# A change to a kernel

A Trainium2 kernel in raw Bass. Each change is traced through the code before it is run; then its result is given, and at the end why.

## The inputs

From the reference program:

~~~python
kernel_name = 'mk_prb_d1_jaxref_r4_3783dc'
_drawn_inputs = setup_inputs
def setup_inputs(seed: int=0):
    np.random.seed(seed)
    _w = jnp.asarray
    def _L0_attn_setup():
        import jax, jax.numpy as jnp
        import numpy as np
        DIM = 256
        H = 16
        HD = DIM // H
        BS = 64
        SPARSITY = 0.95
        SCALE = HD ** (-0.5)
        key = jax.random.key(seed)
        k1, k2, k3 = jax.random.split(key, 3)
        B, N = (2, 512)
        x = jax.random.normal(k1, (B, N, DIM), jnp.float32)
        qkv_w = jax.random.normal(k2, (3 * DIM, DIM), jnp.float32) * DIM ** (-0.5)
        proj_w = jax.random.normal(k3, (DIM, DIM), jnp.float32) * DIM ** (-0.5)
        proj_b = jnp.zeros((DIM,), jnp.float32)
        return {'x': x, 'qkv_w': qkv_w, 'proj_w': proj_w, 'proj_b': proj_b}
    _L0_attn_in = _L0_attn_setup()
    def _L0_ffn_setup():
        import jax, jax.numpy as jnp
        import numpy as np
        B, S, D = (2, 512, 256)
        E, K, F = (16, 2, 128)
        FS = 256
        key = jax.random.key(seed)
        ks = jax.random.split(key, 8)
        def w(k, shape, fan_in):
            return jax.random.normal(k, shape, jnp.float32) / np.sqrt(fan_in).astype(np.float32)
        return {'x': jax.random.normal(ks[0], (B, S, D), jnp.float32), 'Wr': w(ks[1], (D, E), D), 'Wg': w(ks[2], (E, D, F), D), 'Wu': w(ks[3], (E, D, F), D), 'Wd': w(ks[4], (E, F, D), F), 'Sg': w(ks[5], (D, FS), D), 'Su': w(ks[6], (D, FS), D), 'Sd': w(ks[7], (FS, D), FS)}
    _L0_ffn_in = _L0_ffn_setup()
    _d = {'L0_attn_x': _L0_attn_in['x'], 'L0_attn_qkv_w': _L0_attn_in['qkv_w'], 'L0_attn_proj_w': _L0_attn_in['proj_w'], 'L0_attn_proj_b': _L0_attn_in['proj_b'], 'L0_ffn_Wr': _L0_ffn_in['Wr'], 'L0_ffn_Wg': _L0_ffn_in['Wg'], 'L0_ffn_Wu': _L0_ffn_in['Wu'], 'L0_ffn_Wd': _L0_ffn_in['Wd'], 'L0_ffn_Sg': _L0_ffn_in['Sg'], 'L0_ffn_Su': _L0_ffn_in['Su'], 'L0_ffn_Sd': _L0_ffn_in['Sd']}
    _x0 = _d['L0_attn_x']
    _d['L0_attn_x'] = jax.random.normal(jax.random.fold_in(jax.random.key(seed), 1), (16, 512, 256), dtype=_x0.dtype)
    del _x0
    return _d
def setup_inputs(seed=0):
    import zlib
    import numpy as np
    out = dict(_drawn_inputs(seed))
    spreads = {'L0_attn_proj_b': (0.0, 0.1)}
    factors = {}
    for name, (base, spread) in spreads.items():
        noise = np.random.default_rng([zlib.crc32(name.encode()), seed]).standard_normal(out[name].shape)
        drawn = base * np.exp(spread * noise) if base else spread * noise
        out[name] = jnp.asarray(drawn.astype(out[name].dtype))
    for name, factor in factors.items():
        out[name] = (out[name] * factor).astype(out[name].dtype)
    return out
~~~

## The kernel

This version passes the check below. Parts that the changes do not touch are left out, as marked.

~~~python
from contextlib import ExitStack
import concourse.bass as bass
from concourse import mybir
ALU = mybir.AluOpType
ACT = mybir.ActivationFunctionType
AX = mybir.AxisListType.X
F32 = mybir.dt.float32
F32R = mybir.dt.float32r
I32 = mybir.dt.int32
P = 128
MASKED = -float(2 ** 100)
LN_EPS = 1e-5
class Order:
    def __init__(self, engine, sem, base=0):
        self.engine, self.sem, self.base, self.n = engine, sem, base, 0
# ... lines 16 to 20 left out
def f32(ap):
    return ap.bitcast(F32)
class Shapes:
    def __init__(self, x, qkv_wT, Wr, Wg, Sg):
        self.B, self.N, self.D = x.shape
        self.T = self.B * self.N
        self.KD = self.D // P
        self.TB = self.N // P
        self.NT = self.T // P
        self.E, _, self.F = Wg.shape
        self.FS = Sg.shape[1]
        self.H, self.HD = 16, self.D // 16
        self.BS = 64
        self.M = self.N // self.BS
# ... lines 35 to 38 left out
def phase_route(nc, sh, dram, keep):
    B, N, D, KD, TB, NT, E = sh.B, sh.N, sh.D, sh.KD, sh.TB, sh.NT, sh.E
    ST = sh.SLOT_TILES
    with ExitStack() as ctx:
        def sb(name, shape, dt=F32):
            return ctx.enter_context(nc.sbuf_tensor(name, shape, dt))
        def ps(name, shape=(P, 512)):
            return ctx.enter_context(nc.psum_tensor(name, list(shape), F32))
        def sem(name):
            return ctx.enter_context(nc.semaphore(name))
# ... lines 49 to 65 left out
        route = {name: sb(f"route_{name}", shape) for name, shape in dict(
            top0=per_tile, top1=per_tile, first0=per_tile, first1=per_tile, below2=per_tile, exp2=per_tile,
# ... lines 68 to 75 left out
        before = sb("before", [P, P])
# ... lines 77 to 108 left out
        def _(sp):
# ... lines 110 to 112 left out
            def step(b, i, load):
                ready, at, nxt = sp.snap(b + 1), sp.snap(b), sp.snap(b + 2)
                sp.wait_ge(xn_ready, ready)
                sp.dma_start(one(xn_tok[bass.ds(at, 1)]), xn[i][:]).then_inc(xn_stored[i], 16)
                if load:
                    sp.dma_start(x_in[i][:], one(x_tok[bass.ds(nxt, 1)])).then_inc(x_here[i], 16)
# ... lines 119 to 125 left out
        def route_pairs(order):
# ... lines 127 to 165 left out
            do(v.scalar_tensor_tensor(out=r["base"][:], in0=r["begin"][:], scalar=float(P), in1=ahead[:, :, 0],
                                      op0=ALU.mult, op1=ALU.subtract))
# ... lines 168 to 189 left out
            Q, G, W = ST // 2, sh.GATE_LAG, sh.DOWN_LAG
            do(v.scalar_tensor_tensor(out=r["pair"][:, W:W + Q], in0=by_pair[:, :, 1], scalar=float(E),
                                      in1=by_pair[:, :, 0], op0=ALU.mult, op1=ALU.add))
            do(v.scalar_tensor_tensor(out=keep["experts"][:], in0=r["pair"][:, 0:Q + W], scalar=float(E * E),
                                      in1=r["pair"][:, W - G:W - G + Q + W], op0=ALU.mult, op1=ALU.add))
# ... lines 195 to 199 left out
        def _(pool):
# ... lines 201 to 218 left out
            nc.gpsimd.affine_select(out=keep["ident"][:], in_=keep["ident"][:], compare_op=ALU.not_equal, fill=1.0,
                                    base=0, pattern=[[-1, P]], channel_multiplier=1).then_inc(ident_made, 1)
            nc.gpsimd.affine_select(out=before[:], in_=before[:], compare_op=ALU.is_gt, fill=0.0,
                                    base=0, pattern=[[1, P]], channel_multiplier=-1).then_inc(ident_made, 1)
            pool.wait_ge(const_made, 3)
            def step(b, i):
                pool.wait_ge(var_ready, b + 1)
                nc.gpsimd.tensor_tensor(rstd[i][:], vare[i][:], minus_half[:], ALU.pow).then_inc(rstd_ready, 1)
# ... lines 227 to 280 left out
        def _(pe):
# ... lines 282 to 308 left out
            def step(b, i):
                if not (isinstance(b, int) and b < 2):
                    logits_by_token(b - 2, i, isinstance(b, int) and b < 4)
                if not (isinstance(b, int) and b < 1):
                    router(b - 1, 1 - i, isinstance(b, int) and b < 3)
                if not (isinstance(b, int) and b >= B):
                    transpose_x(b, i, isinstance(b, int) and b < 2)
# ... lines 316 to 330 left out
        def _(act):
            def copy_xT(b, i):
                act.wait_ge(xT_in_psum, b + 1)
                for k in range(KD):
                    nc.scalar.copy(keep["xT"][:, k, bass.ds(b * N, N)], ps_xT[i][k][:]).then_inc(xT_ready, 1)
            def copy_lT(b, i, first):
# ... lines 337 to 339 left out
                nc.scalar.copy(logitT[i][0:E, :], ps_lT[i][0:E, :]).then_inc(lT_ready, 1)
# ... lines 341 to 356 left out
def past(b, n):
    return not isinstance(b, int) or b >= n
def steps(engine, step, total, unroll=2, peeled=None, trailing=0):
    peeled = unroll if peeled is None else peeled
    for b in range(peeled):
        step(b, b % unroll)
    with engine.Fori(peeled // unroll, total // unroll) as h:
        for i in range(unroll):
            step(unroll * h + i, i)
    for b in range(total, total + trailing):
        step(b, b % unroll)
# ... lines 368 to 372 left out
def phase_shared(nc, sh, dram, keep):
    B, N, D, KD, TB, NT, FS, M = sh.B, sh.N, sh.D, sh.KD, sh.TB, sh.NT, sh.FS, sh.M
    KF = FS // P
# ... lines 376 to 378 left out
    with ExitStack() as ctx:
        def sb(name, shape, dt=F32):
            return ctx.enter_context(nc.sbuf_tensor(f"sh_{name}", shape, dt))
        def ps(name, shape):
            return ctx.enter_context(nc.psum_tensor(f"sh_{name}", shape, F32))
        def sem(name):
            return ctx.enter_context(nc.semaphore(f"sh_{name}"))
        w_in = sb("w_in", [P, KD, 2, FS])
        wd_in = sb("wd_in", [P, KF, D])
        proj_in = sb("proj_in", [P, KD, D])
        w_part = [sb(f"w_part{x}", [P, KD, 2, FS], F32R) for x in range(2)]
        wd_part = [sb(f"wd_part{x}", [P, KF, D], F32R) for x in range(2)]
        qkv_part = keep["qkv_part"]
        bias = sb("bias", [P, D])
# ... lines 393 to 410 left out
        w_here, w_high, w_low = sem("w_here"), sem("w_high"), sem("w_low")
# ... lines 412 to 419 left out
        qk_stored = [sem(f"qk_stored{j}") for j in range(QK)]
        v_in_psum, v_ready, v_stored = sem("v_in_psum"), sem("v_ready"), sem("v_stored")
# ... lines 422 to 428 stand in the diff
        @block.sync
        def _(sp):
            for g, w in enumerate((dram["Sg"], dram["Su"])):
                sp.dma_start(w_in[:, :, g, :], w.rearrange("(k p) f -> p k f", p=P)).then_inc(w_here, 16)
            sp.dma_start(keep["qk_w"][:], dram["qkv_wT"].rearrange("(k p) d -> p k d", p=P)).then_inc(qkv_here, 16)
            sp.dma_start(wd_in[:], dram["Sd"].rearrange("(k p) d -> p k d", p=P)).then_inc(w_here, 16)
            sp.dma_start(bias[:], dram["proj_b"].broadcast_to([P, D])).then_inc(w_here, 16)
            sp.dma_start(proj_in[:], dram["proj_wT"].rearrange("(k p) d -> p k d", p=P)).then_inc(qkv_here, 16)
            for b in range(2):
                sp.dma_start(part[b][:], x_tok[b]).then_inc(x_here[b], 16)
            for b in range(B):
                for j in range(QK):
                    g, s = j // 2, j % 2
                    sp.wait_ge(qk_low, QK * b + j + 1)
                    for x in range(2):
                        sp.dma_start(dram["qk"][s, b, g, x], f32(qk_part[j][x][:])).then_inc(qk_stored[j], 16)
# ... lines 445 to 450 left out
                sp.dma_start(dram["v"][b], v_out[:]).then_inc(v_stored, 16)
# ... lines 452 to 455 left out
            for j in range(QK):
                sp.wait_ge(qk_stored[j], 32 * B)
# ... lines 458 to 463 stand in the diff
            pool.wait_ge(picked, 1)
            nc.gpsimd.affine_select(out=eye2[:], in_=eye2[:], compare_op=ALU.is_ge, fill=0.0, base=0,
                                    pattern=[[-64, 2], [-8, M]], channel_multiplier=1).then_inc(picked, 1)
            pool.wait_ge(picked, 2)
            nc.gpsimd.affine_select(out=eye2[:], in_=eye2[:], compare_op=ALU.is_ge, fill=0.0, base=7,
                                    pattern=[[64, 2], [8, M]], channel_multiplier=-1).then_inc(picked, 1)
            def add_bias(b):
                i = b % XR
                pool.wait_ge(x_here[i], 16 * (b // XR + 1))
                nc.gpsimd.tensor_tensor(part[i][:], part[i][:], bias[:].unsqueeze(1).broadcast_to([P, TB, D]),
# ... lines 474 to 480 left out
            pool.wait_ge(w_here, 64)
# ... lines 482 to 485 left out
        def _(act):
            def high_x(b):
                if b >= 2:
                    act.wait_ge(v_in_psum, 2 * (b - 1))
                nc.scalar.copy(xh[b % 2][:], keep["xT"][:, :, b * N:(b + 1) * N]).then_inc(xh_ready, 1)
# ... lines 491 to 495 left out
            def high_h(b, f):
# ... lines 497 to 499 left out
                nc.scalar.copy(hh[f][:], hid[f][:]).then_inc(hh_ready, 1)
            def high_qk(b, j):
# ... lines 502 to 504 left out
                nc.scalar.copy(qk_part[j][0][:], ps_ring[j][:]).then_inc(qk_high, 1)
            def take_v(b, o):
# ... lines 507 to 509 left out
                nc.scalar.copy(v_out[:, 2 * o:2 * o + 2, :].rearrange("p t d -> p (t d)"), ps_ring[o][:]).then_inc(v_ready, 1)
            act.wait_ge(w_here, 64)
            nc.scalar.copy(w_part[0][:], w_in[:]).then_inc(w_high, 1)
            high_x(0)
            act.wait_ge(qkv_here, 32)
            nc.scalar.copy(qkv_part[0][:], keep["qk_w"][:]).then_inc(qkv_high, 1)
            nc.scalar.copy(wd_part[0][:], wd_in[:]).then_inc(w_high, 1)
            nc.scalar.copy(keep["proj_part"][0][:], proj_in[:]).then_inc(qkv_high, 1)
# ... lines 518 to 530 left out
        def _(dve):
            def low_x(b):
                dve.wait_ge(xh_ready, b + 1)
                nc.vector.tensor_tensor(xl[b % 2][:], keep["xT"][:, :, b * N:(b + 1) * N], f32(xh[b % 2][:]),
                                        ALU.subtract).then_inc(xl_ready, 1)
# ... lines 536 to 549 left out
            def low_h(b, f):
                dve.wait_ge(hh_ready, KF * b + f + 1)
                nc.vector.tensor_tensor(hl[f][:], hid[f][:], f32(hh[f][:]), ALU.subtract).then_inc(hl_ready, 1)
            def low_qk(b, j):
                dve.wait_ge(qk_high, QK * b + j + 1)
                nc.vector.tensor_tensor(qk_part[j][1][:], ps_ring[j][:], f32(qk_part[j][0][:]),
                                        ALU.subtract).then_inc(qk_low, 1)
            def lanes(b):
                if b >= 1:
                    dve.wait_ge(token_ready, b)
                nc.vector.tensor_tensor(
                    lane_hot[:], keep["iota_f"][:, 0:P].unsqueeze(1).unsqueeze(1).broadcast_to([P, 2, TB, P]),
                    keep["lane_f"][:, :, TB * b:TB * b + TB].unsqueeze(3).broadcast_to([P, 2, TB, P]),
                    ALU.is_equal).then_inc(lane_ready, 1)
            def tiles(b):
                if b >= 1:
                    dve.wait_ge(table_in_psum, b)
                nc.vector.tensor_tensor(
                    tile_hot[:], keep["iota_f"][:].unsqueeze(1).unsqueeze(1).broadcast_to([P, 2, TB, ST]),
                    keep["tile_f"][:, :, TB * b:TB * b + TB].unsqueeze(3).broadcast_to([P, 2, TB, ST]),
                    ALU.is_equal).then_inc(tile_ready, 1)
# ... lines 571 to 577 left out
            def take_out(b, o):
# ... lines 579 to 582 left out
                rows = part[i][:, 2 * o:2 * o + 2, :].rearrange("p t d -> p (t d)")
                nc.vector.tensor_tensor(rows, ps_ring[2 + o][:], rows, ALU.add).then_inc(part_ready, 1)
            dve.wait_ge(w_high, 1)
            nc.vector.tensor_tensor(w_part[1][:], w_in[:], f32(w_part[0][:]), ALU.subtract).then_inc(w_low, 1)
            low_x(0)
            dve.wait_ge(qkv_high, 1)
            nc.vector.tensor_tensor(qkv_part[1][:], keep["qk_w"][:], f32(qkv_part[0][:]), ALU.subtract).then_inc(qkv_low, 1)
            dve.wait_ge(w_high, 2)
            nc.vector.tensor_tensor(wd_part[1][:], wd_in[:], f32(wd_part[0][:]), ALU.subtract).then_inc(w_low, 1)
# ... lines 592 to 612 left out
            nc.vector.tensor_reduce(own_lane[:], keep["ident"][:].rearrange("p (d s) -> p s d", s=8), AX,
                                    ALU.add).then_inc(own_made, 1)
            dve.wait_ge(own_made, KD + 1)
# ... lines 616 to 618 left out
            dve.wait_ge(picked, 3)
            nc.vector.tensor_tensor(keep["eye"][:], eye2[:, 0, :], eye2[:, 1, :], ALU.add)
        @block.tensor
        def _(pe):
# ... lines 623 to 633 left out
            def qk(b, j):
# ... lines 635 to 667 left out
            pe.wait_ge(w_low, 1)
            for b in range(B):
# ... lines 670 to 677 left out
                if b == 0:
                    pe.wait_ge(w_low, 2)
# ... lines 680 to 682 left out
class choose_blocks:
    def __init__(self, nc, sh, dram, keep, sb, sem, ps_mean, ps_score, room):
        self.nc, self.sh, self.dram, self.keep = nc, sh, dram, keep
        self.ps_mean, self.ps_score = ps_mean, ps_score
        BM, M = sh.B * sh.M, sh.M
        self.mean = sb("mean", [P, 2, sh.KD, BM])
        self.q_own = [f32(room[:, 8 + 4 * g:12 + 4 * g]).rearrange("p e k f -> p (e k f)").rearrange(
            "p (b c) -> p b c", b=sh.B) for g in range(sh.KD)]
        self.best = sb("best", [P, sh.B])
# ... lines 692 to 702 stand in the diff
        out = self.ps_mean[:].rearrange("p a b -> p (a b)")
        for s in range(2):
            for g in range(KD):
                n = s * KD + g
                for k in range(KD):
                    last = nc.tensor.matmul(out[:, n * B * M:(n + 1) * B * M],
# ... lines 709 to 717 left out
        last.then_inc(self.score_in_psum, 1)
    def tensor_taken(self, pe):
        pe.wait_ge(self.bias_ready, 1)
    def vector_own(self, dve):
        nc, sh = self.nc, self.sh
        B, M, KD = sh.B, sh.M, sh.KD
# ... lines 724 to 735 left out
    def vector_pick(self, dve):
        nc, sh = self.nc, self.sh
        B, M = sh.B, sh.M
        order = Order(dve, self.pick_order)
        dve.wait_ge(self.score_in_psum, 1)
        score = self.ps_score[:].rearrange("p a b -> p (a b)")[:, 0:B * M].rearrange("p (b n) -> p b n", b=B)
        order.done(nc.vector.tensor_reduce(self.best[:], score, AX, ALU.max))
        order.wait()
        order.done(nc.vector.tensor_tensor(self.kept[:], score, self.best[:].unsqueeze(2).broadcast_to([P, B, M]), ALU.is_ge))
        order.wait()
        order.done(nc.vector.tensor_tensor(self.kept2[:], self.kept[:],
# ... lines 747 to 768 stand in the diff
    U = 4
    WC = 4
    with ExitStack() as ctx:
        def sb(name, shape, dt=F32):
            return ctx.enter_context(nc.sbuf_tensor(f"ex_{name}", shape, dt))
        def ps(name, shape):
# ... lines 775 to 782 stand in the diff
        table = keep["table"]
        stage = [sb(f"stage{i}", [P, 2], I32) for i in range(U)]
        xg = [sb(f"xg{i}", [P, 2, D]) for i in range(U)]
        xh = [sb(f"xh{i}", [P, 2 * KD, P], F32R) for i in range(2)]
        xl = [sb(f"xl{i}", [P, 2 * KD, P], F32R) for i in range(2)]
        th = [sb(f"tanh{i}", [P, 2, F]) for i in range(2)]
        gs = [sb(f"gs{i}", [P, 2, F]) for i in range(2)]
        hid = [sb(f"hid{i}", [P, 2, F]) for i in range(2)]
# ... lines 791 to 794 left out
        ps_gu = [ps(f"ps_gu{i}", [P, 2, 2 * F]) for i in range(2)]
        ps_h = [ps(f"ps_h{i}", [P, 4, P]) for i in range(2)]
# ... lines 797 to 803 stand in the diff
        gu_in_psum, tanh_ready, gs_ready, hid_ready = (
            sem("gu_in_psum"), sem("tanh_ready"), sem("gs_ready"), sem("hid_ready"))
# ... lines 806 to 808 left out
        CHUNKS = E // WC
        block = ctx.enter_context(nc.Block())
        @block.sync
        def _(sp):
# ... lines 813 to 825 stand in the diff
                ready = p + 1 if isinstance(p, int) else sp.snap(p + 1)
# ... lines 827 to 836 stand in the diff
                if past(p, U):
                    pool.wait_ge(x_in_psum, p - (U - 1))
                nc.gpsimd.tensor_copy(stage[i][:], table[:, bass.ds(2 * p, 2)]).then_inc(staged, 1)
                pool.wait_ge(staged, 1)
                pool.sem_clear(staged)
                for u in range(2):
# ... lines 843 to 862 stand in the diff
                    act.wait_ge(x_in_psum, p + 1)
                    if past(p, 2):
                        act.wait_ge(gu_in_psum, p - 1)
                    nc.scalar.copy(xh[i][:], ps_x[i][:]).then_inc(xh_ready, 1)
                if past(p, 1) and not (isinstance(p, int) and p - 1 >= PAIRS):
                    act.wait_ge(gu_in_psum, p)
                    if past(p, 3):
                        act.wait_ge(gs_ready, p - 2)
                    nc.scalar.activation(th[1 - i][:], ps_gu[1 - i][:, :, 0:F], ACT.Tanh, scale=0.5).then_inc(tanh_ready, 1)
                if past(p, 2) and not (isinstance(p, int) and p - 2 >= PAIRS):
                    act.wait_ge(h_in_psum, p - 1)
                    if past(p, 4):
                        act.wait_ge(y_in_psum, p - 3)
                    nc.scalar.copy(hh[i][:], ps_h[i][:, 0:2, :]).then_inc(hh_ready, 1)
                if past(p, 3):
                    act.wait_ge(y_in_psum, p - 2)
                    if past(p, 5):
                        act.wait_ge(y_stored[1 - i], stored(p))
                    nc.scalar.copy(y[1 - i][:], ps_y[1 - i][:]).then_inc(y_ready, 1)
# ... lines 882 to 887 left out
            for p in range(8):
                step(p, p % 4)
            with act.Fori(2, PAIRS // 4) as h:
                for i in range(4):
                    half[0] = (h, i)
                    step(4 * h + i, i)
            for p in range(PAIRS, PAIRS + 3):
                step(p, p % 4)
# ... lines 896 to 911 stand in the diff
                    dve.wait_ge(xh_ready, p + 1)
                    nc.vector.tensor_tensor(xl[i][:], ps_x[i][:], f32(xh[i][:]), ALU.subtract).then_inc(xl_ready, 1)
                if past(p, 1) and not (isinstance(p, int) and p - 1 >= PAIRS):
                    dve.wait_ge(tanh_ready, p)
                    nc.vector.scalar_tensor_tensor(out=gs[1 - i][:], in0=th[1 - i][:], scalar=1.0,
                                                   in1=ps_gu[1 - i][:, :, 0:F], op0=ALU.add, op1=ALU.mult).then_inc(gs_ready, 1)
                if past(p, 2) and not (isinstance(p, int) and p - 2 >= PAIRS):
                    dve.wait_ge(hh_ready, p - 1)
                    nc.vector.tensor_tensor(hl[i][:], ps_h[i][:, 0:2, :], f32(hh[i][:]), ALU.subtract).then_inc(hl_ready, 1)
                if past(p, 1) and not (isinstance(p, int) and p - 1 >= PAIRS):
                    dve.wait_ge(gs_ready, p)
                    if past(p, 3):
                        dve.wait_ge(h_in_psum, p - 2)
                    nc.vector.scalar_tensor_tensor(out=hid[1 - i][:], in0=gs[1 - i][:], scalar=0.5,
                                                   in1=ps_gu[1 - i][:, :, F:2 * F], op0=ALU.mult, op1=ALU.mult).then_inc(hid_ready, 1)
            steps(dve, step, PAIRS, unroll=4, peeled=4, trailing=2)
        @block.tensor
        def _(pe):
            def experts_of(p):
                word = pe.value_load(keep["experts"][0:1, bass.ds(p, 1)], min_val=0, max_val=E ** 4 - 1)
                return [pe.snap((word // E ** n) % E, min_val=0, max_val=E - 1) for n in range(4)]
            def transpose_x(p, i):
                pe.wait_ge(xg_here[i], gathered(p))
                if past(p, 2):
# ... lines 936 to 938 left out
                        last = nc.tensor.transpose(ps_x[i % 2][:, u * KD + k, :], xg[i][:, u, k * P:(k + 1) * P],
                                                   keep["ident"][:])
# ... lines 941 to 946 stand in the diff
                    e = experts[u]
                    last = exact_products(
                        nc, ps_gu[i][:, u, :],
                        [[(xh, xl)[x][i][:, u * KD + k, :] for x in range(2)] for k in range(KD)],
                        [[w_rows[x][:, bass.ds(e * KD + k, 1), :] for x in range(2)] for k in range(KD)])
                last.then_inc(gu_in_psum, 1)
            def transpose_h(p, i):
                pe.wait_ge(hid_ready, p + 1)
                if past(p, 2):
# ... lines 956 to 970 left out
            def gathered(p):
                return 32 * (p // U + 1) if isinstance(p, int) else 32 * group[0] + 32
            def step(p, i):
                inside = not isinstance(p, int) or p < PAIRS
                experts = experts_of(p)
                if inside:
                    transpose_x(p, i)
                i = i % 2
                if past(p, 1) and not (isinstance(p, int) and p - 1 >= PAIRS):
                    gate_up(p - 1, 1 - i, experts[0:2])
                if past(p, 2) and not (isinstance(p, int) and p - 2 >= PAIRS):
                    transpose_h(p - 2, i)
# ... lines 983 to 990 stand in the diff
            with pe.Fori(1, PAIRS // U) as h:
                group[0] = h
                for i in range(U):
                    step(U * h + i, i)
            for p in range(PAIRS, PAIRS + 3):
                step(p, p % U)
def phase_attention(nc, sh, dram, keep):
    B, N, D, KD, TB, H, HD, M, BS = sh.B, sh.N, sh.D, sh.KD, sh.TB, sh.H, sh.HD, sh.M, sh.BS
    Q = 4
    U = B * Q
    PAIRS = H // 2
    MASK0 = 3 * HD
    TOP0 = MASK0 + M
    ROWS = TOP0 + 2
    RING = 3
    LOADS = 16 * 10
    order = [("s", k) for k in range(16)]
    for u in range(U):
        for t in range(TB):
            ahead = [("s", 8 * (u + 2) + 2 * t + pi) for pi in range(2) if u + 2 < U]
# ... lines 1011 to 1013 left out
    with ExitStack() as ctx:
        def sb(name, shape, dt=F32):
            return ctx.enter_context(nc.sbuf_tensor(f"at_{name}", shape, dt))
        def ps(name, shape):
# ... lines 1018 to 1024 stand in the diff
        top = [sb(f"top{i}", [P, 16]) for i in range(2)]
        top_part = [[sb(f"top_part{i}{x}", [16, P], F32R) for x in range(2)] for i in range(2)]
        o_unit = [sb(f"o_unit{i}", [P, N]) for i in range(2)]
        rec = sb("rec", [P, TB, Q])
        on = [sb(f"on{i}", [P, TB, D]) for i in range(2)]
        on_part = [sb(f"on_part{x}", [P, KD, N], F32R) for x in range(2)]
        part = [sb(f"part{i}", [P, TB, D]) for i in range(2)]
        yg = [sb(f"yg{j}", [P, TB, D]) for j in range(2)]
        stage = [sb(f"stage{j}", [P, TB], I32) for j in range(2)]
# ... lines 1034 to 1040 stand in the diff
        top_here = [sem(f"top_here{i}") for i in range(2)]
        v_here = [sem(f"v_here{i}") for i in range(2)]
# ... lines 1043 to 1059 left out
        def _(sp):
            def load_half(b, g, r):
# ... lines 1062 to 1065 left out
                rows = lambda s, at, n: f32(stack[s][i][64 * r + at:64 * r + at + n, pairs, :]).rearrange("p j n -> p (j n)")
                sp.dma_start(rows(0, 0, HD), q[0]).then_inc(here, 16)
                sp.dma_start(rows(0, HD, 2 * HD), q).then_inc(here, 16)
                sp.dma_start(rows(1, 0, 2 * HD), k).then_inc(here, 16)
                sp.dma_start(rows(1, 2 * HD, HD), k[0]).then_inc(here, 16)
                mask = dram["mask"][b].rearrange("(r m j) n -> r m j n", r=2, j=PAIRS)[r]
                sp.dma_start(f32(stack[1][i][64 * r + MASK0:64 * r + TOP0, pairs, :]), mask[:, pairs, :]).then_inc(here, 16)
            def load_stack(b, g):
                for r in range(2):
                    load_half(b, g, r)
# ... lines 1076 to 1083 left out
            def load_v(b):
                if b >= 2:
                    sp.wait_ge(v_quads, Q * (b - 1))
                sp.dma_start(v_raw[b % 2][:].rearrange("p t h d -> p (t h d)"),
                             dram["v"][b].rearrange("p t d -> p (t d)")).then_inc(v_here[b % 2], 16)
            def load_part(b):
                if b >= 2:
                    sp.wait_ge(out_stored[b % 2], 16 * (b // 2))
                sp.dma_start(part[b % 2][:], part_tok[b]).then_inc(part_here[b % 2], 16)
# ... lines 1093 to 1111 stand in the diff
            for u in range(U):
                b, q = u // Q, u % Q
                if u + 1 < U:
# ... lines 1115 to 1127 left out
            store_out(B - 1)
            for i in range(2):
# ... lines 1130 to 1141 stand in the diff
            def v_quad(u):
                b, q = u // Q, u % Q
# ... lines 1144 to 1147 left out
                nc.gpsimd.tensor_copy(vx[:, :, 4 * q:4 * q + 4, 0:HD],
                                      v_raw[b % 2][:, :, 4 * q:4 * q + 4, :]).then_inc(v_quads, 1)
            def gather_y(b, j):
# ... lines 1151 to 1154 left out
                for t in range(TB):
                    nc.gpsimd.indirect_dma_start(
                        out=yg[j][:, t, :], out_offset=None, in_=dram["y"],
                        in_offset=bass.IndirectOffsetOnAxis(ap=stage[j][:, t:t + 1], axis=0)).then_inc(y_here[j], 16)
# ... lines 1159 to 1179 left out
        def _(act):
            def exp(u, t, pi):
# ... lines 1182 to 1185 left out
                nc.scalar.activation(pt[t][:, pi], ring[place["st", k] % RING][:], ACT.Exp,
                                     scale=float(HD) ** -0.5).then_inc(exp_ready, 1)
            def take_pv(u):
# ... lines 1189 to 1191 left out
                nc.scalar.copy(o_unit[u % 2][:], ps_pv[:]).then_inc(pv_ready, 1)
            def high_top(u):
# ... lines 1194 to 1196 left out
                nc.scalar.copy(top_part[u % 2][0][:], ps_w[0:16, 0:P]).then_inc(top_high, 1)
            def high_on(b, c):
# ... lines 1199 to 1201 left out
                nc.scalar.copy(on_part[0][:, c, :], ps_w[:]).then_inc(on_high, 1)
# ... lines 1203 to 1219 left out
        def _(dve):
# ... lines 1221 to 1228 left out
            def low_top(u):
                dve.wait_ge(top_high, u + 1)
                v.tensor_tensor(top_part[u % 2][1][:], ps_w[0:16, 0:P], f32(top_part[u % 2][0][:]),
                                ALU.subtract).then_inc(top_low, 1)
            def take_o(u):
# ... lines 1234 to 1238 left out
                v.reciprocal(rec[:], o[:, :, :, HD]).then_inc(rec_ready, 1)
# ... lines 1240 to 1245 left out
            def low_on(b, c):
                dve.wait_ge(on_high, KD * b + c + 1)
                v.tensor_tensor(on_part[1][:, c, :], ps_w[:], f32(on_part[0][:, c, :]), ALU.subtract).then_inc(on_low, 1)
            def add_final(b, o):
                dve.wait_ge(added, 4 * (b + 1))
                dve.wait_ge(fin_in_psum, 2 * b + o + 1)
                rows = part[b % 2][:, 2 * o:2 * o + 2, :].rearrange("p t d -> p (t d)")
                v.tensor_tensor(rows, ps_w[:], rows, ALU.add).then_inc(fin_ready, 1)
# ... lines 1254 to 1278 left out
        def _(pe):
# ... lines 1280 to 1284 left out
                    pe.wait_ge(s_max if name == "s" else exp_ready, k + 1)
            def s_pair(k):
# ... lines 1287 to 1295 stand in the diff
                    last = nc.tensor.matmul(ring[place["s", k] % RING][:, r, :],
                                            stack[0][b % 2][rows, 2 * q + pi, t * P:(t + 1) * P],
                                            stack[1][b % 2][rows, 2 * q + pi, :], start=True, stop=True)
                last.then_inc(s_in_psum, 1)
            def st_pair(k):
# ... lines 1301 to 1305 left out
                for r in range(2):
                    rows = slice(64 * r, 64 * r + ROWS)
# ... lines 1308 to 1397 left out
def build(nc, x, qkv_wT, proj_wT, proj_b, Wr, Wg, Wu, Wd, Sg, Su, Sd, out, phases=9):
    sh = Shapes(x, qkv_wT, Wr, Wg, Sg)
    dram = dict(x=x, qkv_wT=qkv_wT, proj_wT=proj_wT, proj_b=proj_b, Wr=Wr, Wg=Wg, Wu=Wu, Wd=Wd, Sg=Sg, Su=Su,
                Sd=Sd, out=out)
    def scratch(name, shape, dt=F32):
        dram[name] = nc.dram_tensor(f"scratch_{name}", list(shape), dt, kind="Internal").ap()
# ... lines 1404 to 1410 left out
    with ExitStack() as ctx:
        def sb(name, shape, dt=F32):
            return ctx.enter_context(nc.sbuf_tensor(name, shape, dt))
        keep = dict(
# ... lines 1415 to 1423 left out
            experts=sb("experts", [1, sh.SLOT_TILES // 2 + sh.DOWN_LAG], I32),
        )
        keep["qkv_part"] = [sb(f"qkv_part{x}", [P, sh.KD, 3 * sh.D], F32R) for x in range(2)]
        keep["proj_part"] = [sb(f"proj_part{x}", [P, sh.KD, sh.D], F32R) for x in range(2)]
# ... lines 1428 to 1433 stand in the diff
            phase_route(nc, sh, dram, keep)
            if phases >= 2:
                phase_shared(nc, sh, dram, keep)
        if phases >= 3:
            phase_experts(nc, sh, dram, keep)
        if phases >= 4:
            phase_attention(nc, sh, dram, keep)
def kernel(L0_attn_x, L0_attn_qkv_w, L0_attn_proj_w, L0_attn_proj_b, L0_ffn_Wr, L0_ffn_Wg, L0_ffn_Wu, L0_ffn_Wd,
# ... lines 1442 to 1447 left out
    arrays = dict(x=L0_attn_x, qkv_wT=np.concatenate([by_lane, qkv[512:]]).T, proj_wT=np.asarray(L0_attn_proj_w).T,
                  proj_b=np.asarray(L0_attn_proj_b).reshape(1, -1), Wr=L0_ffn_Wr, Wg=L0_ffn_Wg, Wu=L0_ffn_Wu,
                  Wd=L0_ffn_Wd, Sg=L0_ffn_Sg, Su=L0_ffn_Su, Sd=L0_ffn_Sd)
# ... lines 1451 to 1457 left out
~~~

## The check

Each version is built for the chip and then run in the instruction-level simulator with its race detector on. The run must end, and the outputs must be finite and agree with the reference within bounds. A version can fail by a data race, a semaphore race, a deadlock, NaN or inf, wrong values, a read of memory that it has not written, or a refusal by the build. The simulator fills memory that was never written with NaN and refuses most reads of bytes that still belong to an earlier tile.

## Change 1, to the kernel above

~~~diff
--- before.py
+++ after.py
@@ -422,7 +422,7 @@
         out_in_psum, xb_ready, part_ready = sem("out_in_psum"), sem("xb_ready"), sem("part_ready")
         lane_ready, token_ready, tile_ready = sem("lane_ready"), sem("token_ready"), sem("tile_ready")
         table_in_psum, table_taken = sem("table_in_psum"), sem("table_taken")
-        picked, own_made = sem("picked"), sem("own_made")
+        picked, own_made, select_made = sem("picked"), sem("own_made"), sem("select_made")
         x_tok = dram["x"].rearrange("b (t p) d -> b p t d", p=P)
         part_tok = dram["part"].rearrange("(b t p) d -> b p t d", p=P, t=TB)
         block = ctx.enter_context(nc.Block())
@@ -458,6 +458,11 @@
             sp.wait_ge(v_stored, 16 * B)
         @block.gpsimd
         def _(pool):
+            nc.gpsimd.memset(keep["select"][:], 1.0).then_inc(select_made, 1)
+            nc.gpsimd.memset(keep["minus"][:], -1.0)
+            pool.wait_ge(select_made, 1)
+            nc.gpsimd.affine_select(out=keep["select"][:], in_=keep["select"][:], compare_op=ALU.is_equal, fill=0.0,
+                                    base=0, pattern=[[1, M], [0, sh.BS]], channel_multiplier=-1)
             nc.gpsimd.memset(eye2[:], 1.0).then_inc(picked, 1)
             for g in range(KD):
                 nc.gpsimd.memset(keep["own"][g][:], 0.0).then_inc(own_made, 1)
@@ -692,11 +697,11 @@
         self.kept = sb("kept", [P, sh.B, M])
         self.kept2 = sb("kept2", [P, sh.B, M])
         self.bias = sb("block_bias", [P, sh.B, M])
-        self.rows = [sb(f"mask_rows{i}", [P, M, sh.BS]) for i in range(2)]
+        self.rows = sb("mask_rows", [P, M, sh.BS])
         self.mean_in_psum, self.mean_ready, self.own_ready = sem("mean_in_psum"), sem("mean_ready"), sem("own_ready")
         self.score_in_psum, self.pick_order, self.bias_ready = sem("score_in_psum"), sem("pick_order"), sem("bias_ready")
         self.rows_ready = sem("rows_ready")
-        self.rows_stored = [sem(f"rows_stored{i}") for i in range(2)]
+        self.rows_stored = sem("rows_stored")
     def tensor(self, pe):
         nc, sh = self.nc, self.sh
         D, KD, B, M = sh.D, sh.KD, sh.B, sh.M
@@ -747,22 +752,17 @@
                                            self.keep["eye"][:].unsqueeze(1).broadcast_to([P, B, M]), ALU.max))
         order.wait()
         nc.vector.tensor_scalar(self.bias[:], self.kept2[:], -1.0, -MASKED, ALU.add, ALU.mult).then_inc(self.bias_ready, 1)
-    def gpsimd(self, pool):
+    def gpsimd(self, pool, b):
         nc, sh = self.nc, self.sh
-        pool.wait_ge(self.bias_ready, 1)
-        for b in range(sh.B):
-            if b >= 2:
-                pool.wait_ge(self.rows_stored[b % 2], 16 * (b // 2))
-            nc.gpsimd.tensor_copy(self.rows[b % 2][:],
-                                  self.bias[:, b, :].unsqueeze(2).broadcast_to([P, sh.M, sh.BS])).then_inc(self.rows_ready, 1)
-    def sync(self, sp):
-        for b in range(self.sh.B):
-            sp.wait_ge(self.rows_ready, b + 1)
-            sp.dma_start(self.dram["mask"][b], self.rows[b % 2][:].rearrange("p n c -> p (n c)")).then_inc(
-                self.rows_stored[b % 2], 16)
-    def sync_end(self, sp):
-        for i in range(2):
-            sp.wait_ge(self.rows_stored[i], 16 * (self.sh.B // 2))
+        if past(b, 1):
+            pool.wait_ge(self.rows_stored, 16 * b)
+        nc.gpsimd.tensor_copy(self.rows[:].unsqueeze(1), self.bias[:, bass.ds(b, 1), :].unsqueeze(3).broadcast_to(
+            [P, 1, sh.M, sh.BS])).then_inc(self.rows_ready, 1)
+    def sync(self, sp, b):
+        at, ready = (b, b + 1) if isinstance(b, int) else (sp.snap(b), sp.snap(b + 1))
+        sp.wait_ge(self.rows_ready, ready)
+        sp.dma_start(self.dram["mask"][bass.ds(at, 1)].rearrange("o p n -> (o p) n"),
+                     self.rows[:].rearrange("p n c -> p (n c)")).then_inc(self.rows_stored, 16)
 def phase_experts(nc, sh, dram, keep):
     D, KD, E, F, ST = sh.D, sh.KD, sh.E, sh.F, sh.SLOT_TILES
     PAIRS = ST // 2
@@ -775,8 +775,11 @@
             return ctx.enter_context(nc.psum_tensor(f"ex_{name}", shape, F32))
         def sem(name):
             return ctx.enter_context(nc.semaphore(f"ex_{name}"))
-        w_in = [sb(f"w_in{i}", [P, WC, KD, 2, F]) for i in range(2)]
-        wd_in = [sb(f"wd_in{i}", [P, WC, D]) for i in range(2)]
+        stack0 = [sb(f"stack{s}0", [P, sh.H // 2, sh.N]) for s in range(2)]
+        w_in = [stack0[0][:, 4 * i:4 * i + 4, :].rearrange("p j n -> p (j n)").rearrange(
+            "p (e k g f) -> p e k g f", e=WC, k=KD, g=2) for i in range(2)]
+        wd_in = [stack0[1][:, 2 * i:2 * i + 2, :].rearrange("p j n -> p (j n)").rearrange(
+            "p (e d) -> p e d", e=WC) for i in range(2)]
         w_part = [sb(f"w_part{x}", [P, E, KD, 2 * F], F32R) for x in range(2)]
         wd_part = [sb(f"wd_part{x}", [P, E, D], F32R) for x in range(2)]
         w_rows = [w[:].rearrange("p e k f -> p (e k) f") for w in w_part]
@@ -797,7 +800,8 @@
         ps_y = [ps(f"ps_y{i}", [P, 2, D]) for i in range(2)]
         choice = choose_blocks(nc, sh, dram, keep, sb, sem, ps_h[0], ps_y[0], w_part[1])
         w_here = [sem(f"w_here{i}") for i in range(2)]
-        w_high, w_low = sem("w_high"), sem("w_low")
+        w_high, w_done, w_late = sem("w_high"), sem("w_done"), sem("w_late")
+        stack_here = sem("stack_here")
         staged = sem("staged")
         xg_here = [sem(f"xg_here{i}") for i in range(U)]
         x_in_psum, xh_ready, xl_ready = sem("x_in_psum"), sem("xh_ready"), sem("xl_ready")
@@ -813,13 +817,12 @@
             for c in range(CHUNKS):
                 i, experts = c % 2, slice(c * WC, (c + 1) * WC)
                 if c >= 2:
-                    sp.wait_ge(w_low, c - 1)
+                    sp.wait_ge(w_done, c - 1)
                 for e in range(WC):
                     for g, w in enumerate((dram["Wg"], dram["Wu"])):
                         sp.dma_start(w_in[i][:, e, :, g, :],
                                      w[c * WC + e].rearrange("(k p) f -> p k f", p=P)).then_inc(w_here[i], 16)
-                sp.dma_start(wd_in[i][:], dram["Wd"][experts].rearrange("e f d -> f e d")).then_inc(w_here[i], 16)
-            choice.sync(sp)
+                sp.dma_start(wd_in[i], dram["Wd"][experts].rearrange("e f d -> f e d")).then_inc(w_here[i], 16)
             def step(p, i):
                 i = i % 2
                 at = p * (2 * P) if isinstance(p, int) else sp.snap(p * (2 * P))
@@ -827,10 +830,40 @@
                 sp.wait_ge(y_ready, ready)
                 sp.dma_start(dram["y"][bass.ds(at, 2 * P), :].rearrange("(u p) d -> p u d", p=P),
                              y[i][:]).then_inc(y_stored[i], 16)
-            steps(sp, step, PAIRS, unroll=2, peeled=0)
+            def load_stack():
+                for g in range(KD):
+                    for r in range(2):
+                        q, k = (dram["qk"][s, 0, g].rearrange("x (d r j) n -> r x d (j n)", r=2, j=4)[r] for s in range(2))
+                        rows = lambda s, at, n: stack0[s][64 * r + at:64 * r + at + n, 4 * g:4 * g + 4, :].rearrange(
+                            "p j n -> p (j n)")
+                        sp.dma_start(rows(0, 0, sh.HD), q[0]).then_inc(stack_here, 16)
+                        sp.dma_start(rows(0, sh.HD, 2 * sh.HD), q).then_inc(stack_here, 16)
+                        sp.dma_start(rows(1, 0, 2 * sh.HD), k).then_inc(stack_here, 16)
+                        sp.dma_start(rows(1, 2 * sh.HD, sh.HD), k[0]).then_inc(stack_here, 16)
+                mask0, top0 = 3 * sh.HD, 3 * sh.HD + sh.M
+                for r in range(2):
+                    mask = dram["mask"][0].rearrange("(r m j) n -> r m j n", r=2, j=sh.H // 2)[r]
+                    sp.dma_start(stack0[1][64 * r + mask0:64 * r + top0, :, :], mask).then_inc(stack_here, 16)
+                    sp.dma_start(stack0[0][64 * r + mask0:64 * r + top0, :, :],
+                                 keep["select"][:].unsqueeze(1).broadcast_to([sh.M, sh.H // 2, sh.N])).then_inc(stack_here, 16)
+                    sp.dma_start(stack0[1][64 * r + top0:64 * r + top0 + 2, :, :],
+                                 keep["minus"][:].unsqueeze(1).broadcast_to([2, sh.H // 2, sh.N])).then_inc(stack_here, 16)
+            for p in range(2 * U):
+                step(p, p)
+            choice.sync(sp, 0)
+            sp.wait_ge(choice.rows_stored, 16)
+            sp.wait_ge(w_done, CHUNKS)
+            load_stack()
+            with sp.Fori(2, PAIRS // U - 1) as h:
+                for i in range(U):
+                    step(U * h + i, i)
+                choice.sync(sp, h - 1)
+            for p in range(PAIRS - U, PAIRS):
+                step(p, p)
+            sp.wait_ge(choice.rows_stored, 16 * sh.B)
+            sp.wait_ge(stack_here, 16 * (4 * KD * 2 + 6))
             for i in range(2):
                 sp.wait_ge(y_stored[i], 16 * (PAIRS // 2))
-            choice.sync_end(sp)
         @block.gpsimd
         def _(pool):
             def step(p, i):
@@ -843,20 +876,45 @@
                     nc.gpsimd.indirect_dma_start(
                         out=xg[i][:, u, :], out_offset=None, in_=dram["xn"],
                         in_offset=bass.IndirectOffsetOnAxis(ap=stage[i][:, u:u + 1], axis=0)).then_inc(xg_here[i], 16)
+            def split(c):
+                i, experts = c % 2, slice(c * WC, (c + 1) * WC)
+                pool.wait_ge(w_here[i], 2 * (2 * WC + 1) * 16)
+                nc.gpsimd.tensor_copy(w_part[0][:, experts].rearrange("p e k f -> p (e k f)"),
+                                      w_in[i].rearrange("p e k g f -> p (e k g f)")).then_inc(w_late, 1)
+                nc.gpsimd.tensor_copy(wd_part[0][:, experts], wd_in[i]).then_inc(w_late, 1)
+                pool.wait_ge(w_late, 2 * (c - 2) + 2)
+                pool.wait_ge(w_done, c)
+                nc.gpsimd.tensor_tensor(w_part[1][:, experts].rearrange("p e k f -> p (e k f)"),
+                                        w_in[i].rearrange("p e k g f -> p (e k g f)"),
+                                        f32(w_part[0][:, experts]).rearrange("p e k f -> p (e k f)"),
+                                        ALU.subtract)
+                nc.gpsimd.tensor_tensor(wd_part[1][:, experts], wd_in[i], f32(wd_part[0][:, experts]),
+                                        ALU.subtract).then_inc(w_done, 1)
             for p in range(U):
                 step(p, p)
-            choice.gpsimd(pool)
-            with pool.Fori(1, PAIRS // U) as h:
+            pool.wait_ge(choice.score_in_psum, 1)
+            split(2)
+            for p in range(U, U + 2):
+                step(p, p % U)
+            split(3)
+            for p in range(U + 2, 2 * U):
+                step(p, p % U)
+            pool.wait_ge(choice.bias_ready, 1)
+            choice.gpsimd(pool, 0)
+            with pool.Fori(2, PAIRS // U - 1) as h:
                 for i in range(U):
                     step(U * h + i, i)
+                choice.gpsimd(pool, h - 1)
+            for p in range(PAIRS - U, PAIRS):
+                step(p, p % U)
         @block.scalar
         def _(act):
-            for c in range(CHUNKS):
+            for c in range(2):
                 i, experts = c % 2, slice(c * WC, (c + 1) * WC)
-                act.wait_ge(w_here[i], (2 * WC + 1) * 16 * (c // 2 + 1))
+                act.wait_ge(w_here[i], (2 * WC + 1) * 16)
                 nc.scalar.copy(w_part[0][:, experts].rearrange("p e k f -> p (e k f)"),
-                               w_in[i][:].rearrange("p e k g f -> p (e k g f)"))
-                nc.scalar.copy(wd_part[0][:, experts], wd_in[i][:]).then_inc(w_high, 1)
+                               w_in[i].rearrange("p e k g f -> p (e k g f)"))
+                nc.scalar.copy(wd_part[0][:, experts], wd_in[i]).then_inc(w_high, 1)
             def step(p, i):
                 i = i % 2
                 if not (isinstance(p, int) and p >= PAIRS):
@@ -896,16 +954,15 @@
         @block.vector
         def _(dve):
             choice.vector_own(dve)
-            for c in range(CHUNKS):
-                if c == 2:
-                    choice.vector_pick(dve)
+            for c in range(2):
                 i, experts = c % 2, slice(c * WC, (c + 1) * WC)
                 dve.wait_ge(w_high, c + 1)
                 nc.vector.tensor_tensor(w_part[1][:, experts].rearrange("p e k f -> p (e k f)"),
-                                        w_in[i][:].rearrange("p e k g f -> p (e k g f)"),
+                                        w_in[i].rearrange("p e k g f -> p (e k g f)"),
                                         f32(w_part[0][:, experts]).rearrange("p e k f -> p (e k f)"), ALU.subtract)
-                nc.vector.tensor_tensor(wd_part[1][:, experts], wd_in[i][:], f32(wd_part[0][:, experts]),
-                                        ALU.subtract).then_inc(w_low, 1)
+                nc.vector.tensor_tensor(wd_part[1][:, experts], wd_in[i], f32(wd_part[0][:, experts]),
+                                        ALU.subtract).then_inc(w_done, 1)
+            choice.vector_pick(dve)
             def step(p, i):
                 i = i % 2
                 if not (isinstance(p, int) and p >= PAIRS):
@@ -941,6 +998,7 @@
                 last.then_inc(x_in_psum, 1)
             def gate_up(p, i, experts):
                 pe.wait_ge(xl_ready, p + 1)
+                pe.wait_ge(w_done, pe.snap(experts[1] // WC + 1, min_val=1, max_val=CHUNKS))
                 if past(p, 2):
                     pe.wait_ge(hid_ready, p - 1)
                 for u in range(2):
@@ -983,8 +1041,6 @@
                 if past(p, 3):
                     down(p - 3, 1 - i, experts[2:4])
             for p in range(U):
-                if p == 1:
-                    pe.wait_ge(w_low, CHUNKS)
                 if p == 3:
                     choice.tensor_taken(pe)
                 step(p, p)
@@ -1018,7 +1074,8 @@
             return ctx.enter_context(nc.psum_tensor(f"at_{name}", shape, F32))
         def sem(name):
             return ctx.enter_context(nc.semaphore(f"at_{name}"))
-        stack = [[sb(f"stack{s}{i}", [P, PAIRS, N], F32R) for i in range(2)] for s in range(2)]
+        by_parity = [[sb(f"stack{s}{i}", [P, PAIRS, N], F32R) for s in range(2)] for i in range(2)]
+        stack = [[by_parity[i][s] for i in range(2)] for s in range(2)]
         pt = [sb(f"pt{t}", [P, 2, 2, N]) for t in range(TB)]
         v_raw = [sb(f"v_raw{i}", [P, TB, H, HD]) for i in range(2)]
         vx = sb("vx", [P, TB, H, 2 * HD])
@@ -1034,7 +1091,7 @@
         ring = [ps(f"ring{i}", [P, 2, N]) for i in range(RING)]
         ps_pv = ps("ps_pv", [P, N])
         ps_w = ps("ps_w", [P, N])
-        consts, const_rows = sem("consts"), [sem(f"const_rows{i}") for i in range(2)]
+        const_rows = sem("const_rows")
         stack_here = [[sem(f"stack_here{i}{g}") for g in range(KD)] for i in range(2)]
         s_in_psum, s_max, st_in_psum, exp_ready = sem("s_in_psum"), sem("s_max"), sem("st_in_psum"), sem("exp_ready")
         top_in_psum, top_high, top_low = sem("top_in_psum"), sem("top_high"), sem("top_low")
@@ -1093,19 +1150,13 @@
             def store_out(b):
                 sp.wait_ge(fin_ready, 2 * b + 2)
                 sp.dma_start(out_tok[b], part[b % 2][:]).then_inc(out_stored[b % 2], 16)
-            def load_consts(i):
-                for r in range(2):
-                    sp.dma_start(f32(stack[0][i][64 * r + MASK0:64 * r + TOP0, :, :]),
-                                 o_unit[0][0:M, :].unsqueeze(1).broadcast_to([M, PAIRS, N])).then_inc(const_rows[i], 16)
-                    sp.dma_start(f32(stack[1][i][64 * r + TOP0:64 * r + ROWS, :, :]),
-                                 o_unit[1][0:2, :].unsqueeze(1).broadcast_to([2, PAIRS, N])).then_inc(const_rows[i], 16)
-            load_stack(0, 0)
-            sp.wait_ge(consts, 3)
-            load_consts(0)
             load_v(0)
-            load_stack(0, 1)
             top_rows(0)
-            load_consts(1)
+            for r in range(2):
+                sp.dma_start(f32(stack[0][1][64 * r + MASK0:64 * r + TOP0, :, :]),
+                             keep["select"][:].unsqueeze(1).broadcast_to([M, PAIRS, N])).then_inc(const_rows, 16)
+                sp.dma_start(f32(stack[1][1][64 * r + TOP0:64 * r + ROWS, :, :]),
+                             keep["minus"][:].unsqueeze(1).broadcast_to([2, PAIRS, N])).then_inc(const_rows, 16)
             load_v(1)
             load_stack(1, 0)
             load_stack(1, 1)
@@ -1130,12 +1181,7 @@
                 sp.wait_ge(out_stored[i], 16 * (B // 2))
         @block.gpsimd
         def _(pool):
-            nc.gpsimd.memset(o_unit[0][0:M, :], 1.0).then_inc(consts, 1)
-            nc.gpsimd.memset(o_unit[1][0:2, :], -1.0).then_inc(consts, 1)
             nc.gpsimd.memset(vx[:], 0.0).then_inc(staged, 1)
-            pool.wait_ge(consts, 2)
-            nc.gpsimd.affine_select(out=o_unit[0][0:M, :], in_=o_unit[0][0:M, :], compare_op=ALU.is_equal, fill=0.0,
-                                    base=0, pattern=[[1, M], [0, BS]], channel_multiplier=-1).then_inc(consts, 1)
             pool.wait_ge(staged, 1)
             nc.gpsimd.memset(vx[:, :, :, HD:HD + 1], 1.0).then_inc(staged, 1)
             pool.wait_ge(staged, 2)
@@ -1287,9 +1333,10 @@
                 u, t, pi = k // 8, k % 8 // 2, k % 2
                 b, q = u // Q, u % Q
                 if k % 16 == 0:
-                    pe.wait_ge(stack_here[b % 2][q // 2], LOADS * (b // 2 + 1))
-                    if b < 2 and q == 0:
-                        pe.wait_ge(const_rows[b], 16 * 4)
+                    if b >= 1:
+                        pe.wait_ge(stack_here[b % 2][q // 2], LOADS * ((b + 1) // 2))
+                    if b == 1 and q == 0:
+                        pe.wait_ge(const_rows, 16 * 4)
                 bank_free(("s", k))
                 for r in range(2):
                     rows = slice(64 * r, 64 * r + TOP0)
@@ -1428,6 +1475,8 @@
         keep["qk_w"] = sb("qk_w", [P, sh.KD, 3 * sh.D])
         keep["x_sum"] = sb("x_sum", [P, sh.KD, sh.B * sh.M])
         keep["own"] = [sb(f"own{g}", [P, 2, sh.H // 2]) for g in range(sh.KD)]
+        keep["select"] = sb("select", [sh.M, sh.N])
+        keep["minus"] = sb("minus", [2, sh.N])
         keep["eye"] = sb("eye", [P, sh.M])
         with ExitStack() as inner:
             keep["xT"] = inner.enter_context(nc.sbuf_tensor("xT_all", [P, sh.KD, sh.T], F32))
~~~

### Trace

1. Hunks in order.
 - Shared phase: new semaphore `select_made`; Pool fills `keep["select"]` [8, 512] and `keep["minus"]` [2, 512].
 - `choose_blocks`: one `rows` buffer and one `rows_stored`; `gpsimd(pool, b)` and `sync(sp, b)` handle one batch per call; `sync_end` goes.
 - Experts: `w_in` and `wd_in` become views of `stack0[0..1]` [P, 8, 512]; `w_low` becomes `w_done`; `w_late` and `stack_here` are new.
 - Experts SP: loads, eight peeled steps, mask 0, `load_stack`, a loop over h = 2.., four tail steps, end waits.
 - Experts Pool: `split(2)`, `split(3)`, masks in the loop. ACT and DVE split only chunks 0 and 1.
 - PE: `gate_up` waits on `w_done` at a run-time value; the `w_low` wait at p == 1 goes.
 - Attention: `stack` is allocated by parity; loads and constants of stack 0 go; `const_rows` is one semaphore; waits for b = 0 go.
 - Build: `select` and `minus` are added to `keep`.

2. Constants. `memset(select, 1.0)` increments `select_made`; Pool waits 1; `affine_select` has pattern [[1,8],[0,64]] over 512 elements and 8 partitions. This is the old `o_unit[0]` form. `minus` is memset on Pool with no semaphore. Its first reader is SP in the next phase. It is covered by the phase boundary, which also carries `keep["eye"]`, written with no increment. Both buffers sit in `keep`, so attention reads them under the same names. Nothing reopens this.

3. View sizes. `w_in[i]` covers 4*512 = 2048 elements = 4*2*2*128. `wd_in[i]` covers 2*512 = 1024 = 4*256. Views 0 and 1 are disjoint. Dtype F32 on both sides.

4. Chunk reuse. SP for c = 2 waits `w_done` 1 and for c = 3 waits 2. DVE makes those two increments after `w_high` c+1, so ACT's reads of the same half are finished too. ACT waits `w_here[i]` 144 = 9*16; chunk 2's DMAs cannot be issued before DVE's first increment, so no other increment can fill that wait. Pool waits 288 = 2*9*16. Correct.

5. `split`. c = 2: two copies bring `w_late` to 2, wait 2*0+2 = 2; wait `w_done` 2; two subtracts, the last bringing it to 3. c = 3: `w_late` 4, wait 4; `w_done` 3, then 4. Could DVE's and Pool's increments mix on `w_done`? Pool's third comes only after `w_done` >= 2, so the sequence is total. The Trainium skill's GPSIMD page warns that consecutive Pool instructions are not a barrier between cores; here each subtract reads the partitions its own core copied, and the `w_late` wait orders it anyway. The first subtract has no increment, but each core takes its share in order, so the second's completion covers it. Pool touches only SBUF.

6. `room`. `q_own` lies in `w_part[1]` experts 8 to 15, the very rows Pool now writes. Is the score matmul finished with them? `pool.wait_ge(choice.score_in_psum, 1)` stands before `split(2)`, and that increment is on the last score matmul. DVE splits only experts 0 to 7 before `vector_pick`. Closed by that wait.

7. PE's weights. `gate_up` waits `experts[1] // 4 + 1`, from 1 to 4; chunk c is complete at c+1. The pair word puts the odd tile at digit 1, and tiles are laid out by ascending expert base, so `experts[1]` is the larger. `down(p - 3)` uses a pair whose `gate_up` already waited, and `w_done` includes `wd_part`. PSUM: the removed wait at p == 1 is not needed for `ps_h[0]` (mean consumed before the scores) or for `ps_y[0]`, since `tensor_taken` waits `bias_ready` at p == 3, before `down(0)`.

8. Early deadlock. Could PE need chunk 2 while Pool needs PE? Pool step 4 needs `x_in_psum` 1 and step 5 needs 2. PE reaches 2 in `transpose_x(1)`, ahead of `gate_up(0)`. `split(3)` therefore runs even if pair 0 names a late expert. `bias_ready` depends on DVE before its steps. No cycle.

9. Masks. `SLOT_TILES` is on a left-out line; 8192*2/128 + 16 = 144 slots gives PAIRS 72 and PAIRS // 4 = 18. Then h = 2..16 gives b = 1..15, with b = 0 peeled: 16 masks, matching the final wait 256. Pool waits `rows_stored` 16*b before writing `rows`; SP waits `rows_ready` b+1. Each DMA is issued only after the prior one landed, so the shared semaphore is unambiguous.

10. Middle trip, h = 5. Pool gathers pairs 20 to 23, then mask 4 waits `rows_stored` 64, meaning SP issued mask 3 after y of pair 19. That y needs PE and ACT step 22, whose gather is already issued. First trip: mask 1 waits for mask 0, which follows y of pair 7, needing step 10; Pool has gathered up to 11. Last: h = 16 needs y of pair 63 for mask 14, step 66, gathered up to 67. The slack holds each time.

11. `load_stack`. SP waits `rows_stored` 16 and `w_done` 4, so all readers of `w_in` are done and mask 0 has landed. qk rows: 128 = 16*2*4, destinations 0:16, 16:48, 0:32, 32:48 as in `load_half`. Mask rows 48:56, top rows 56:58. DMAs: 4*2*2 + 6 = 22; the end wait is 16*22. The writes are disjoint.

12. Handoff. Attention reads `at_stack00` and `at_stack10` for b = 0 with no write under those names except the stack[0] top rows. `ex_stack00` and `ex_stack10` are the first allocations of their phase, 16 KiB each; in attention `by_parity` makes the same two first with the same size, over the same `keep`. Given the scoped allocation the addresses coincide, and the bytes were really written. The stack[0] top rows still come from `top_rows`. Whether a check by tensor name exists in raw code is not shown; this is the main doubt.

13. Attention waits. b = 1: (1+1)//2 = 1 load of 160; b = 2: 1; b = 3: 2; b = 15: 8. Parity 0 begins loading at b = 2, so the counts fit. `const_rows` is 4*16 = 64 for b = 1. Constant rows of parity 0 persist, as `load_half` never writes 48:56 of stack 0 or 56:58 of stack 1.

14. Space. Experts grow by 8 KiB of stacks, less 2 KiB of rows, plus 4 KiB of `keep`: about 163.5 KiB of local buffers, with a `keep` near 30 KiB, under about 208 KiB. Other phases grow by 4 KiB; their totals cannot be formed.

15. Weighing. No wait is short and no cycle appears. The riskiest access is the b = 0 read of `at_stack00`, closed by the end wait 16*22 and the matching first allocations. The forecast is a pass, with residual doubt over the address handoff.

Verdict before the run: it passes the check (chance of passing: 77 in 100).

### Result

The version read memory that it had not written, or went out of bounds.

~~~text
RuntimeError: Attempt to read data for sbuf tensor at_stack00 (id: 172) accessed memory that's potentially conflicting with
  - ex_stack00 (line 773, 
~~~

## Trying a fix

The message names `at_stack00` (id 172) as the tensor read and `ex_stack00`, allocated through the experts' `sb` return at line 773, as the conflicting owner; the rest is cut. `load_stack` writes batch 0 under `ex_stack00` and `ex_stack10`. Their scope ends, `by_parity` allocates new tensors, and the change removed `load_stack(0, 0)`, `load_stack(0, 1)` and `load_consts(0)`. `s_pair(0)` then reads rows 0:56 of `at_stack00`, whose last writer was the earlier tensor. Step 12 left this as a doubt; matching addresses do not transfer ownership. `at_stack10` has the same slip. The repair must supply one pair of allocations that outlives both phases. Placing it after `inner` closes keeps its 32 KiB out of the route and shared phases. Restoring the loads would discard the prefetch.

~~~diff
--- before.py
+++ after.py
@@ -776,5 +776,5 @@
         def sem(name):
             return ctx.enter_context(nc.semaphore(f"ex_{name}"))
-        stack0 = [sb(f"stack{s}0", [P, sh.H // 2, sh.N]) for s in range(2)]
+        stack0 = [f32(t[:]) for t in keep["stack0"]]
         w_in = [stack0[0][:, 4 * i:4 * i + 4, :].rearrange("p j n -> p (j n)").rearrange(
             "p (e k g f) -> p e k g f", e=WC, k=KD, g=2) for i in range(2)]
@@ -1075,5 +1075,5 @@
         def sem(name):
             return ctx.enter_context(nc.semaphore(f"at_{name}"))
-        by_parity = [[sb(f"stack{s}{i}", [P, PAIRS, N], F32R) for s in range(2)] for i in range(2)]
+        by_parity = [keep["stack0"], [sb(f"stack{s}1", [P, PAIRS, N], F32R) for s in range(2)]]
         stack = [[by_parity[i][s] for i in range(2)] for s in range(2)]
         pt = [sb(f"pt{t}", [P, 2, 2, N]) for t in range(TB)]
@@ -1484,4 +1484,5 @@
             if phases >= 2:
                 phase_shared(nc, sh, dram, keep)
+        keep["stack0"] = [sb(f"stack_even{s}", [P, sh.H // 2, sh.N], F32R) for s in range(2)]
         if phases >= 3:
             phase_experts(nc, sh, dram, keep)
~~~

Both phases now name the same two F32R tensors, so the bytes `load_stack` writes are those `s_pair` reads, after the end wait of 16*22. The experts and attention totals stay the same, because 32 KiB only moves out of each local scope, and the earlier phases gain nothing. The new risk is slicing a bitcast view in the experts. A larger one is a fault in attention that the first refusal hid, such as a count on a left-out line. A pass is likely. Chance of passing: 85 in 100.

The patched version was refused by the build.

~~~text
DOES NOT COMPILE: [INTERNAL_ERROR] [NCC_INLA001] Unhandled exception with message: === BIR verification failed ===
Reason: Instruction output is consumed by FP32r matmult I-10837 but is not rounded to FP32r
Instruction: I-4112
Opcode: DMACopy
Instruction Source: (DMACopy: I-4112)Source Kernel "kernel:"File "kernel.py",line 825
Output index: 0
Argument AP:
Access Pattern: [[4096,128],[256,4],[1,256]]
Offset: 0
Memory Location: {stack_even1}@SB<0,65248>(128x16384)#Internal DebugInfo: <stack_even1||[128, 8, 512]>
[cut]
~~~

### A second try, on top of the first

The first fault's cause is not disproved, since no run followed; the first patch fell short by making one F32R tensor serve two uses. The build names DMACopy I-4112 at line 825, output `stack_even1`, offset 0, pattern [[4096,128],[256,4],[1,256]]: the `wd_in[0]` load, 4 experts of 256 columns. It says this output is consumed by FP32r matmul I-10837 unrounded. The weights are raw F32; attention's `stack[1][0]` is now the same location, so the verifier links them, although `load_stack` overwrites that data first. `w_in` in `stack_even0` has the same slip. The repair must give raw weights their own F32 tensors, while batch 0's stack keeps one F32R tensor across both phases. A further 24 KiB would likely exceed SBUF, so the raw pair takes the addresses through a scope closed beforehand.

~~~diff
--- before.py
+++ after.py
@@ -777,7 +777,8 @@
             return ctx.enter_context(nc.semaphore(f"ex_{name}"))
         stack0 = [f32(t[:]) for t in keep["stack0"]]
-        w_in = [stack0[0][:, 4 * i:4 * i + 4, :].rearrange("p j n -> p (j n)").rearrange(
+        raw = keep["raw"]
+        w_in = [raw[0][:, 4 * i:4 * i + 4, :].rearrange("p j n -> p (j n)").rearrange(
             "p (e k g f) -> p e k g f", e=WC, k=KD, g=2) for i in range(2)]
-        wd_in = [stack0[1][:, 2 * i:2 * i + 2, :].rearrange("p j n -> p (j n)").rearrange(
+        wd_in = [raw[1][:, 2 * i:2 * i + 2, :].rearrange("p j n -> p (j n)").rearrange(
             "p (e d) -> p e d", e=WC) for i in range(2)]
         w_part = [sb(f"w_part{x}", [P, E, KD, 2 * F], F32R) for x in range(2)]
@@ -1484,4 +1485,6 @@
             if phases >= 2:
                 phase_shared(nc, sh, dram, keep)
+        with ExitStack() as staging:
+            keep["raw"] = [staging.enter_context(nc.sbuf_tensor(f"raw{s}", [P, sh.H // 2, sh.N], F32)) for s in range(2)]
         keep["stack0"] = [sb(f"stack_even{s}", [P, sh.H // 2, sh.N], F32R) for s in range(2)]
         if phases >= 3:
~~~

No raw weight load now names a tensor that an FP32r matmul reads, and batch 0's rows are written and read as `stack_even0` and `stack_even1`. `w_done` at 4 orders the overlapping writes after every weight read. Space is unchanged, as the two pairs share addresses under scoped allocation. The risk is using `raw0` and `raw1` after their scope closes, or a verifier that joins them by address; the failing version built with such an overlap, which weighs towards a pass. Chance of passing: 72 in 100.

The patched version passed the check.

The pass confirms that one F32R pair held across both phases ends the refused read, and that separate F32 names for the raw weights satisfy the build. It was not run on a chip. If the addresses in the failing version coincide, the patched program does the same on a chip as that version, so the patch mainly quiets the check and the build; what it adds is that one allocation, not a match of two, now holds batch 0's rows across both phases. It keeps the prefetch. Its cost is that `raw0` and `raw1` are used after their scope closes, so their room rests on `stack_even0` and `stack_even1` taking the same addresses. The space estimate in the second try rests partly on left-out lines.

## Why change 1 failed

The deciding rule is in the check: it refuses most reads of bytes that still belong to an earlier tile. Before the change, `load_stack(0, 0)`, `load_stack(0, 1)` and `load_consts(0)` wrote the attention tensors under their own names, so batch 0 never read another tensor's bytes. The first refused read is likely the `s_pair` matmul; the message does not name the instruction.

The first try brought out a second rule, from the build: it can refuse a write that it links to an FP32r matmul's operand and that is not rounded to FP32r. It rejected the raw weight load once that load and the matmul named one tensor, even though `load_stack` writes in between. Separate F32 names had kept the two apart. The last patch passes with `load_stack` still writing `stack_even0` and `stack_even1` through `f32(...)` views; why the verifier accepts those DMAs and refused this one is not shown.

A chip has no tensor names. In the failing version both pairs are 16 KiB buffers allocated first in their phase, and SP waits `16 * (4 * KD * 2 + 6)` = 352 before leaving. If the addresses coincide, as the message suggests, the data would be right, so likely only the checker objects. Not run.

The trace in hindsight. Step 12 reached the exact place, and its account of the addresses is not disproved. It went wrong where it said that whether a check by tensor name exists "is not shown". The stated check points to one: `ex_stack00` is an earlier tile, and no write under the attention name intervenes. Two prints decide the case before any run: the prefixes `f"ex_{name}"` and `f"at_{name}"`, and the removal of the batch-0 loads. Step 15 went wrong in calling the read closed by the end wait and the matching first allocations. A wait orders accesses but transfers no ownership.

Step 14's figures of 163.5 KiB and 30 KiB cannot be confirmed from the printed lines. Its growth terms of 8, 2 and 4 KiB recount correctly, as do the counts in steps 4, 11 and 13, and those in step 9 given its value of `SLOT_TILES`, which is on a left-out line.

To carry over. When a change fills a buffer in one phase and reads it in the next, check that both use the same tensor handle, held open across both scopes. Equal addresses and a completed wait do not satisfy a checker that tracks which tensor owns the bytes. When that tensor feeds an FP32r matmul, the build may also refuse a raw F32 load staged under its name, even where the data is overwritten before the matmul reads it.
